# Gated pairwise layer with ELU residual, then top-2 mixture of experts

A Trainium2 kernel in raw Bass, and a series of changes to it. Each change is traced through the code, then its result is given.

The kernel normalises, gates and combines `x`, `z2` and `z3`, adds an ELU residual into `X`, and then sends each row through its two chosen experts. The expert part works on `TILES = 76` tiles of 128 rows: the first `HALF = 38` are gathered from `xrows` and scattered to `brows`, and the other 38 are loaded from `brows` and scattered to the output. A ring of `RING = 8` slots holds the tiles. The scalar engine normalises each tile of the first `HALF` and applies Gelu for every tile, the tensor engine transposes and multiplies, and the vector engine adds biases and weights the result, each running its stages through `tiles` at fixed offsets. Explicit semaphores such as `fxn`, `ftx`, `fxc`, `fad`, `fge`, `fy`, `g_in`, `b_in` and `sct` order the engines and the DMAs.

## The inputs

The reference program's inputs, by name, type and shape:

~~~text
x: float32 [1, 32, 128, 128]
L0_conv_z2: float32 [1, 32, 128, 128]
L0_conv_z3: float32 [1, 32, 128, 128]
L0_conv_ln1_w: float32 [32]
L0_conv_ln1_b: float32 [32]
L0_conv_ln2_w: float32 [32]
L0_conv_ln2_b: float32 [32]
L0_conv_ln3_w: float32 [32]
L0_conv_ln3_b: float32 [32]
L0_conv_ln5_w: float32 [32]
L0_conv_ln5_b: float32 [32]
L0_conv_l1_w: float32 [32, 32]
L0_conv_l1_b: float32 [32]
L0_conv_l2_w: float32 [32, 32]
L0_conv_l2_b: float32 [32]
L0_conv_l3_w: float32 [32, 32]
L0_conv_l3_b: float32 [32]
L0_conv_l4_w: float32 [32, 32]
L0_conv_l4_b: float32 [32]
L0_conv_l5_w: float32 [32, 32]
L0_conv_l5_b: float32 [32]
L0_conv_g1_w: float32 [32, 32]
L0_conv_g1_b: float32 [32]
L0_conv_g2_w: float32 [32, 32]
L0_conv_g2_b: float32 [32]
L0_conv_g3_w: float32 [32, 32]
L0_conv_g3_b: float32 [32]
L0_conv_g4_w: float32 [32, 32]
L0_conv_g4_b: float32 [32]
L0_conv_g5_w: float32 [32, 32]
L0_conv_g5_b: float32 [32]
L0_ffn_W_g: float32 [128, 8]
L0_ffn_w1: float32 [8, 128, 512]
L0_ffn_b1: float32 [8, 512]
L0_ffn_w2: float32 [8, 512, 128]
L0_ffn_b2: float32 [8, 128]
~~~

## The kernel

This version passes the check below. Parts that the changes do not touch are left out, as marked.

~~~python
from contextlib import ExitStack
import concourse.bass as bass
from concourse import mybir
ALU = mybir.AluOpType
ACT = mybir.ActivationFunctionType
F32 = mybir.dt.float32
BF16 = mybir.dt.bfloat16
I32 = mybir.dt.int32
AX = mybir.AxisListType
P = 128
C = 32
Q = P // C
CH = P // Q
NCH = 4
SLOTS = 10
NA = 9
GROUPS = [(0, 5), (5, 7), (7, 9), (9, 10)]
E_ = 8
F = 512
K_ = F // P
TOP = 2
HALF = C + E_ - 2
TILES = 2 * HALF
RING = 8
SIDE = 8
ROW = P + SIDE
WIDE = P + ROW
RS_, BIAS_, P_LO, P_HI, TO_B, TO_OUT = range(6)
NOWHERE = 8000
EPS_C, EPS = 1e-6, 1e-5
def build(nc, x, z2, z3, conv_w, conv_b, ln_p, W_g, w1, b1, w2, b2, out):
    with ExitStack() as ctx:
        def sb(name, shape, dt=F32):
            return ctx.enter_context(nc.sbuf_tensor(name, shape, dt))
        def sem(name):
            return ctx.enter_context(nc.semaphore(name))
        bank = [ctx.enter_context(nc.psum_tensor(f"bank{i}", [P, 512], F32)) for i in range(8)]
        XR = sb("XR", [P, C, ROW])
        X = XR[:, :, SIDE:ROW]
        XRi = XR[:].rearrange("p c w -> p (c w)").bitcast(I32).rearrange("p (c w) -> p c w", c=C)
        Z23 = sb("Z23", [P, 2, C, P])
        Z2, Z3 = Z23[:, 0], Z23[:, 1]
        ZA = sb("ZA", [P, C, P])
        ZB = sb("ZB", [P, C, P])
        ZD = sb("ZD", [P, P, C])
        p2T = sb("p2T", [P, C, P])
        p3T = sb("p3T", [P, C, P])
        z12, z13 = Z2, Z3
        R = sb("R", [P, SLOTS, Q, C])
        RS = sb("RS", [P, SLOTS, Q, C])
        lnp = sb("lnp", [P, 4, 2])
        lnb = sb("lnb", [P, 96])
        braw = sb("braw", [96, C])
        BD = sb("BD", [P, NA, Q, C])
        ldif = sb("ldif", [P, 3])
        blkd = sb("blkd", [P, 3, P])
        ZDf = ZD[:].rearrange("p a b -> p (a b)")
        bsum = ZDf[0:96, 0:P]
        bhi = ZDf[0:96, 2048:2048 + P // 2].bitcast(BF16)
        bmid = ZDf[0:96, 3072:3072 + P // 2].bitcast(BF16)
        BB = sb("BB", [96, P], BF16)
        pick3 = sb("pick3", [96, P], BF16)
        ident = sb("ident", [P, P])
        blk = sb("blk", [P, P])
        cen = sb("cen", [P, P])
        sq = sb("sq", [P, 2, 512])
        sd = sb("sd", [P, 2, 512])
        rn = sb("rn", [P, 2, 512])
        sg = sb("sg", [P, 2, 256])
        epsc = sb("epsc", [P, 1])
        onec = sb("onec", [P, 1])
        bn = sb("bn", [P, C, 6])
        st = sb("st", [P, 8, C])
        mu = sb("mu", [P, P])
        var = sb("var", [P, P])
        rsd = sb("rsd", [P, P])
        sig5 = ZA[:].rearrange("p a b -> p (a b)").rearrange("p (j c) -> p j c", c=C)
        Zt = ZB[:].rearrange("p a b -> p (a b)").rearrange("p (j c) -> p j c", c=C)
        T5 = p2T
        elu_b = p3T[:].rearrange("p a b -> p (a b)")[:, 0:2048].rearrange("p (k n f) -> p k n f", k=2, n=2)
        um, ue = elu_b[:, 0], elu_b[:, 1]
        Z1_ACT = 24
        PIECES = 2
        NZ = 16
        cen_bank = [0, 1, 4, 5, 6, 7]
        proj_bank = [6, 7, 4, 5]
        BIASES = [(5, 7, 6, 0), (7, 9, 6, 256), (9, 10, 7, 0), (4, 5, 7, 128), (0, 4, 5, 0)]
        NORM = [1, 2, 3, 0, 0]
        w1s = Z2.rearrange("p c j -> p (c j)")
        w2s = Z3.rearrange("p c j -> p (c j)")
        b1r = sb("b1r", [E_ * K_, P])
        b1T = sb("b1T", [P, E_ * K_])
        b2s = sb("b2s", [P, E_ * P])
        XT = p2T
        BH = p3T[:].rearrange("p a b -> p (a b)").bitcast(BF16)[:, 0:P * C].rearrange("p (r n) -> p r n", n=C)
        AW = sb("AW", [P, 2, HALF, C], BF16)
        count_r = ZDf.bitcast(BF16)[:, 0:P * C].rearrange("p (r n) -> p r n", n=C)
        wg = sb("wg", [P, E_])
        wg_cen = sb("wg_cen", [P, 32])
        lgT = sb("lgT", [P, 2, 4 * P])
        mean_p = sb("mean_p", [P, P])
        ZAf = ZA[:].rearrange("p a b -> p (a b)")
        rt = ZAf.rearrange("p (k n) -> p k n", k=8)
        te = ZB[:].rearrange("p a b -> p (a b)")[:, 0:TILES * E_].rearrange("p (t e) -> p t e", e=E_)
        rs_ = sb("rs_", [P, 14, C])
        pp = sb("pp", [P, 6, C])
        re_ = sb("re_", [P, 10, TOP, E_])
        ntile = sb("ntile", [P, 2, TOP * E_], I32)
        slot = sb("slot", [P, TOP, C])
        sloti = sb("sloti", [P, 3, C], I32)
        slota = sb("slota", [P, 2, C], BF16)
        cnt = sb("cnt", [P, TOP * E_], BF16)
        lower = sb("lower", [P, P], BF16)
        ones = sb("ones", [P, P], BF16)
        iota_w = sb("iota_w", [P, P])
        iota_p = sb("iota_p", [P, 1])
        cnum = sb("cnum", [P, C], BF16)
        w8 = sb("w8", [P, E_])
        zeros = sb("zeros", [P, TOP * C * E_])
        vt = sb("vt", [P, 3, HALF])
        idx = sb("idx", [P, HALF], I32)
        tef = sb("tef", [P, TILES])
        tile_e = sb("tile_e", [P, TILES], I32)
        XTf = XT[:].rearrange("p c i -> p (c i)")
        xgT = sb("xgT", [P, 2, P])
        yb = sb("yb", [P, 2, P])
# ... lines 127 to 134 left out
        xrows = nc.dram_tensor("xrows", (C * P + 1, ROW), F32)
        brows = nc.dram_tensor("brows", (HALF * P, WIDE), F32)
# ... lines 137 to 142 left out
        s |= {n: sem(n) for n in (
# ... lines 144 to 149 left out
            "t5 t5c t5d cen5 sq5 var5 ln5 rn5 norm5 pr5 u5 um5 ue5 y5 x2 out_done").split()}
        block = ctx.enter_context(nc.Block())
        x_v = x.rearrange("a c i j -> i (a c) j")
        out_rows = out.rearrange("a c i j -> (a c i) j")
        def rsqrt(act, out, v, ready, count, done, before):
            act.wait_ge(s[ready], count)
            act.activation(out, v, ACT.Ln).then_inc(s[done], 1)
            act.wait_ge(s[done], before + 1)
            act.activation(out, out, ACT.Exp, scale=-0.5).then_inc(s[done], 1)
        def z1(eng, a, b, signal):
            eng.wait_ge(s["xrs"], 2)
            for c in range(a, b):
                eng.tensor_scalar(ZA[:, c, :], X[:, c, :], st[:, 2, c:c + 1], st[:, 6, c:c + 1],
                                  ALU.subtract, ALU.mult).then_inc(s[signal], 1)
        T5_DVE = (1, 4)
        def t5_copied(eng, n):
            by_dve = sum(t <= n for t in T5_DVE)
            if n in T5_DVE:
                eng.wait_ge(s["t5d"], by_dve)
            else:
                eng.wait_ge(s["t5c"], n + 1 - by_dve)
        def elu_exp(act, n):
            act.wait_ge(s["um5"], n + 1)
            if n >= 2:
                act.wait_ge(s["y5"], n - 1)
            act.activation(ue[:, n % 2, :], um[:, n % 2, :], ACT.Exp).then_inc(s["ue5"], 1)
        def elu_add(dve, n):
            U = sig5[:, 16 * n:16 * n + 16, :].rearrange("p j c -> p (j c)")
            dve.wait_ge(s["ue5"], n + 1)
            dve.scalar_tensor_tensor(U, ue[:, n % 2, :], -1.0, U, ALU.add, ALU.max).then_inc(s["y5"], 1)
        def x_add(pool, n):
            pool.wait_ge(s["y5"], n + 1)
            xs = X[:, :, 16 * n:16 * n + 16].rearrange("p c j -> p j c")
            pool.tensor_tensor(xs, xs, sig5[:, 16 * n:16 * n + 16, :], ALU.add).then_inc(s["x2"], 1)
        def row_stats(dve, eps, tag, base):
            me, mo, ve, vo = bn[:, :, 1], bn[:, :, 4], bn[:, :, 2], bn[:, :, 5]
            dve.tensor_tensor(st[:, 0, :], me, mo, ALU.add).then_inc(s[tag], 1)
            dve.tensor_tensor(st[:, 1, :], me, mo, ALU.subtract).then_inc(s[tag], 1)
            dve.tensor_tensor(st[:, 3, :], ve, vo, ALU.add).then_inc(s[tag], 1)
            dve.wait_ge(s[tag], base + 3)
            dve.tensor_scalar(st[:, 2, :], st[:, 0, :], 0.5, None, ALU.mult)
            dve.scalar_tensor_tensor(st[:, 4, :], st[:, 1, :], 0.25, st[:, 1, :], ALU.mult, ALU.mult)\
                .then_inc(s[tag], 1)
            dve.tensor_scalar(st[:, 7, :], st[:, 3, :], 1.0 / P, eps, ALU.mult, ALU.add).then_inc(s[tag], 1)
            dve.wait_ge(s[tag], base + 5)
            dve.tensor_tensor(st[:, 5, :], st[:, 7, :], st[:, 4, :], ALU.add).then_inc(s[tag], 1)
        def past(eng, signal, n):
            if n > 0:
                eng.wait_ge(signal, n)
        def load_experts(eng, expert_of, quad):
            _, vals = nc.values_load_multi_w_load_instructions(
                tile_e[0:1, 4 * quad:4 * quad + 4], engines=(eng.engine,), min_val=0, max_val=E_ - 1,
                skip_runtime_bounds_check_because="the table's entries are a count of 0 to 8, cut at 7")
            expert_of[quad] = vals
        def tiles(eng, expert_of, *stages):
            for first in (0, HALF):
                for t in range(first - 3, first + HALF):
                    for quad in range(TILES // 4):
                        if quad not in expert_of and 4 * quad <= t + 3 < 4 * quad + 4:
                            load_experts(eng, expert_of, quad)
                    for stage, ahead in stages:
                        if first <= t + ahead < first + HALF:
                            stage(t + ahead)
        def reused(t):
            return 16 * (t // RING)
        def busy_work(pe, n):
            for _ in range(n):
                pe.matmul(bank[3][:, :], blk[:], RS[:, 0:4].rearrange("p s q c -> p (s q c)"), start=True, stop=True)
        def logits(pe, h):
            pe.wait_ge(s["txlc"], 4 * h + 4)
            for g in range(4):
                c = 16 * h + 4 * g
                mm = pe.matmul(bank[6 + h][32 * g:32 * g + 32, :], wg_cen[:],
                               XT[:, c:c + 4, :].rearrange("p c i -> p (c i)"), start=True, stop=True)
            mm.then_inc(s["lgt"], 1)
        def logits_turned(pe, h):
            pe.wait_ge(s["lgc"], h + 1)
            for v in range(4):
                mm = pe.transpose(bank[1 + h][:, v * P:(v + 1) * P], lgT[:, h, v * P:(v + 1) * P], ident[:])
            mm.then_inc(s["lgx"], 1)
        @block.sync
        def _(sp):
            for h in range(0, C, C // 2):
                for q in range(Q):
                    sp.dma_start(Z2[q * C:(q + 1) * C, h:h + C // 2, :], z2[0, :, q * C + h:q * C + h + C // 2, :])\
                        .then_inc(s["z2b_in" if h else "z2a_in"], 16)
            sp.wait_ge(s["r_zero"], 2)
            for q in range(Q):
                sp.dma_start(R[q * C:(q + 1) * C, :, q, :], conv_w).then_inc(s["diag_in"], 16)
            for q in range(Q):
                sp.dma_start(lnp[q * C:(q + 1) * C, :, :], ln_p).then_inc(s["lnp_in"], 16)
            sp.dma_start(braw[:, :], conv_b[NA, :].partition_broadcast(96)).then_inc(s["braw_in"], 16)
            sp.dma_start(X[:, :, :], x_v).then_inc(s["x_in"], 16)
            for q in range(Q):
                sp.dma_start(Z3[q * C:(q + 1) * C, :, :], z3[0, :, q * C:(q + 1) * C, :]).then_inc(s["z3_in"], 16)
            for q in range(Q):
                sp.dma_start(BD[q * C:(q + 1) * C, :, q, :], conv_b[0:NA, :].partition_broadcast(C))\
                    .then_inc(s["bd_in"], 16)
            sp.dma_start(b1r[:], b1.rearrange("e (k f) -> (e k) f", k=K_)).then_inc(s["b1_in"], 16)
            sp.dma_start(wg[:], W_g).then_inc(s["wg_in"], 16)
            sp.dma_start(b2s[:], b2.rearrange("e h -> (e h)").partition_broadcast(P)).then_inc(s["w_in"], 16)
            sp.wait_ge(s["blank_set"], 3)
            sp.dma_start(brows.ap().rearrange("(t p) w -> p t w", p=P),
                         blank[:].unsqueeze(1).to_broadcast([P, HALF, WIDE])).then_inc(s["blank_out"], 16)
            sp.dma_start(xrows.ap()[C * P:C * P + 1, :], blank[0:1, P:WIDE]).then_inc(s["blank_out"], 16)
            sp.wait_ge(s["ein"], 8)
            sp.dma_start(w1s.rearrange("p (e f) -> p e f", e=E_), w1.rearrange("e h f -> h e f")).then_inc(s["w_in"], 16)
            sp.dma_start(w2s.rearrange("p (e k h) -> p e k h", e=E_, h=P), w2.rearrange("e (k p) h -> p e k h", p=P))\
                .then_inc(s["w_in"], 16)
            sp.wait_ge(s["side_set"], 3)
            sp.wait_ge(s["p_set"], 2)
            sp.wait_ge(s["x2"], 8)
            sp.dma_start(xrows.ap()[0:C * P, :].rearrange("(i c) w -> i (c w)", c=C),
                         XR[:].rearrange("p c w -> p (c w)")).then_inc(s["xr_out"], 16)
            for u in range(RING):
                sp.wait_ge(sct[u], 16 * -(-(HALF - u) // RING))
            for t in range(HALF, TILES):
                if t >= HALF + RING:
                    sp.wait_ge(sct[t % RING], reused(t))
                sp.dma_start(ring[:, t % RING, :], brows.ap()[(t - HALF) * P:(t - HALF + 1) * P, :])\
                    .then_inc(b_in[t % RING], 16)
            for u in range(RING):
                sp.wait_ge(sct[u], 16 * -(-(TILES - u) // RING))
        @block.gpsimd
        def _(pool):
# ... lines 275 to 335 left out
            p1, p2, first_lo, first_hi = rs_[:, 8, :], rs_[:, 9, :], rs_[:, 10, :], rs_[:, 11, :]
            for k, (g, p) in enumerate(((first_lo, p1), (first_hi, p2), (first_hi, p1), (first_lo, p2))):
                pool.tensor_tensor(pp[:, k, :], g, p, ALU.mult).then_inc(s["pg"], 1)
            pool.wait_ge(s["pg"], 4)
            pool.tensor_tensor(XR[:, :, P_LO], pp[:, 0, :], pp[:, 1, :], ALU.add).then_inc(s["p_set"], 1)
            pool.tensor_tensor(XR[:, :, P_HI], pp[:, 2, :], pp[:, 3, :], ALU.add).then_inc(s["p_set"], 1)
            def gather(t):
                if t >= RING:
                    pool.wait_ge(sct[t % RING], reused(t))
                pool.indirect_dma_start(out=ring[:, t % RING, P:WIDE], out_offset=None, in_=xrows.ap(),
                                        in_offset=bass.IndirectOffsetOnAxis(ap=idx[:, t:t + 1], axis=0))\
                    .then_inc(g_in[t % RING], 16)
            def scatter(t):
                pool.wait_ge(s["fy"], t + 1)
                if t < HALF:
                    pool.indirect_dma_start(
                        out=brows.ap(), in_=ring[:, t % RING, :], in_offset=None,
                        out_offset=bass.IndirectOffsetOnAxis(ap=ringi[:, t % RING, P + TO_B:P + TO_B + 1], axis=0),
                        bounds_check=HALF * P - 1, oob_is_err=False).then_inc(sct[t % RING], 16)
                else:
                    pool.indirect_dma_start(
                        out=out_rows, in_=ring[:, t % RING, ROW:WIDE], in_offset=None,
                        out_offset=bass.IndirectOffsetOnAxis(ap=ringi[:, t % RING, P + TO_OUT:P + TO_OUT + 1], axis=0),
                        bounds_check=C * P - 1, oob_is_err=False).then_inc(sct[t % RING], 16)
# ... lines 360 to 362 left out
            for t in range(RING):
                gather(t)
            for t in range(TILES):
                scatter(t)
                if RING <= t + 6 < HALF:
                    gather(t + 6)
        @block.tensor
        def _(pe):
            def centre(g):
                pe.wait_ge(s["z2a_in" if g < 4 else "z2b_in" if g < 8 else "z3_in"], 64)
                if g == 3:
                    pe.wait_ge(s["bsum_set"], 1)
                    pe.wait_ge(s["rs_set"], 5)
                if g >= 6:
                    pe.wait_ge(s["zn"], g - 5)
                pe.matmul(bank[cen_bank[g % 6]][:, :], cen[:], Z23[:, g // 8, 4 * (g % 8):4 * (g % 8) + 4, :]
                          .rearrange("p i j -> p (i j)"), start=True, stop=True).then_inc(s["cenz"], 1)
# ... lines 380 to 384 left out
            pe.wait_ge(s["lnb_set"], 4)
            for n, (a, b, bk, col) in enumerate(BIASES):
                rows, lhsT = (96, lnb[:]) if n == 2 else (P, blkd[:, NORM[n], :])
                pe.matmul(bank[bk][0:rows, col:col + (b - a) * P], lhsT,
# ... lines 389 to 415 left out
            def t1(k):
                pe.wait_ge(s["anorm"], k + 1)
                for h in range(2):
                    n = 2 * k + h
                    if n >= 2:
                        pe.wait_ge(s["t1c" if n % 2 == 0 else "t1d"], n // 2)
                    for v in range(4):
                        j0 = (4 * n + v) * 4
                        mm = pe.transpose(bank[n % 2][:, v * P:(v + 1) * P],
                                          ZD[:, j0:j0 + 4, :].rearrange("p j c -> p (j c)"), ident[:])
                    mm.then_inc(s["t1"], 1)
# ... lines 427 to 473 left out
            def t5(n):
                if n:
                    t5_copied(pe, n - 1)
                else:
                    pe.wait_ge(s["einc"], 8)
                for v in range(4):
                    mm = pe.transpose(bank[0][:, v * P:(v + 1) * P],
                                      Zt[:, 16 * n + 4 * v:16 * n + 4 * v + 4, :].rearrange("p j c -> p (j c)"),
                                      ident[:])
                mm.then_inc(s["t5"], 1)
            def centre5(n):
                t5_copied(pe, n)
                if n >= 3:
                    pe.wait_ge(s["norm5"], n - 2)
                pe.matmul(bank[1 + n % 3][:, :], cen[:], T5[:, 4 * n:4 * n + 4, :].rearrange("p a b -> p (a b)"),
                          start=True, stop=True).then_inc(s["cen5"], 1)
            def var5(n):
                pe.wait_ge(s["sq5"], n + 1)
                if n >= 2:
                    pe.wait_ge(s["ln5"], n - 1)
                pe.matmul(bank[4 + n % 2][:, :], blk[:], sq[:, n % 2, :], start=True, stop=True).then_inc(s["var5"], 1)
            def proj5(n):
                pe.wait_ge(s["norm5"], n + 1)
                if n >= 2:
                    pe.wait_ge(s["u5"], n - 1)
                o = bank[6 + n % 2]
                pe.wait_ge(s["bb_set"], 3)
                pe.matmul(o[:, :], pick3[:], BB[:, :].unsqueeze(1).to_broadcast([96, 4, P]),
                          start=True, stop=False)
                for v in range(4):
                    mm = pe.matmul(o[:, v * P:(v + 1) * P], T5[:, 4 * n + v, :], RS[:, 9].rearrange("p q c -> p (q c)"),
                                   start=False, stop=(v == 3))
                mm.then_inc(s["pr5"], 1)
            for n in range(-2, 9):
                for stage, ahead in ((t5, 2), (centre5, 1), (var5, 0), (proj5, -1)):
                    if 0 <= n + ahead < 8:
                        stage(n + ahead)
            busy_work(pe, 6)
            for n in range(8):
                pe.wait_ge(s["x2"], 8)
                if n >= 2:
                    pe.wait_ge(s["txlc"], n - 1)
                for v in range(4):
                    mm = pe.transpose(bank[4 + n % 2][:, v * P:(v + 1) * P], X[:, 4 * n + v, :], ident[:])
                mm.then_inc(s["txl"], 1)
                if n == 5:
                    logits(pe, 0)
            logits(pe, 1)
            logits_turned(pe, 0)
            logits_turned(pe, 1)
            pe.wait_ge(s["wk"], 1)
            pe.wait_ge(s["mh_set"], 14)
            pe.matmul(bank[7][:, 0:TOP * E_], lower[:], cnt[:], start=True, stop=True)
            pe.matmul(bank[7][:, TOP * E_:2 * TOP * E_], ones[:], cnt[:], start=True, stop=True)\
                .then_inc(s["rank"], 1)
            for n in range(C):
                piece = C // PIECES
                if n % piece == 0:
                    pe.wait_ge(s["aw_set"], n // piece + 1)
                    pe.wait_ge(s["vmm"], 3 * (n // piece + 1))
                mm = pe.matmul(bank[0][:, 0:2 * HALF], BH[:, :, n], AW[:, :, :, n].rearrange("p a t -> p (a t)"),
                               start=(n == 0), stop=(n == C - 1))
            mm.then_inc(s["ve"], 1)
            pe.wait_ge(s["te_set"], 4)
            expert_of = {}
            def x_turn(t):
                if t < HALF:
                    pe.wait_ge(s["fxn"], t + 1)
                else:
                    pe.wait_ge(b_in[t % RING], 16 * ((t - HALF) // RING + 1))
                past(pe, s["fxc"], t - 1)
                pe.transpose(bank[t % 2][:, 0:P], ring[:, t % RING, 0:P], ident[:]).then_inc(s["ftx"], 1)
            def up(n):
                pe.wait_ge(s["fxc"], n + 1)
                past(pe, s["fad"], n - 1)
                pe.wait_ge(s["fw1"], n + 1)
                for k in range(K_):
                    mm = pe.matmul(bank[2 + n % 2][:, k * P:(k + 1) * P], w1t[:, n % 2, k * P:(k + 1) * P],
                                   xgT[:, n % 2, :], start=True, stop=True)
                mm.then_inc(s["fm1"], 1)
            def down(n):
                e = expert_of[n // 4][n % 4]
                pe.wait_ge(s["fge"], n + 1)
                past(pe, s["fyb"], n - 1)
                for k in range(K_):
                    mm = pe.matmul(bank[6 + n % 2][:, 0:P], hg[:, n % 2, k * P:(k + 1) * P],
                                   w2s[:, bass.ds(e * F + k * P, P)], start=(k == 0), stop=(k == K_ - 1))
                mm.then_inc(s["fm2"], 1)
            tiles(pe, expert_of, (x_turn, 2), (up, 1), (down, 0))
        @block.scalar
        def _(act):
            act.preload_act_table_set("natural_log_exp_and_others")
            act.wait_ge(s["mh_set"], 7)
            def square(g):
                act.wait_ge(s["cenz"], g + 1)
                if g >= 2:
                    act.wait_ge(s["varz"], g - 1)
                act.activation(sq[:, g % 2, :], bank[cen_bank[g % 6]][:, :], ACT.Square).then_inc(s["sqz"], 1)
            square(0)
            for g in range(NZ):
                if g + 1 < NZ:
                    square(g + 1)
                act.wait_ge(s["varz"], g + 1)
                if g >= 2:
                    act.wait_ge(s["zn"], g - 1)
                act.activation(sd[:, g % 2, :], bank[2 + g % 2][:, :], ACT.Ln, bias=epsc[:, 0:1])\
                    .then_inc(s["lnz"], 1)
                act.wait_ge(s["lnz"], g + 1)
                act.activation(rn[:, g % 2, :], sd[:, g % 2, :], ACT.Exp, scale=-0.5).then_inc(s["rnz"], 1)
                if g == 10:
                    rsqrt(act, st[:, 6, :], st[:, 5, :], "xst", 6, "xrs", 0)
            def sigma(tag, m, before):
                act.wait_ge(s["pr" + tag], m + 1)
                if m >= 2:
                    act.wait_ge(s["gate" + tag], m - 1)
                elif before:
                    act.wait_ge(s["gate2"], 15 + m)
                act.activation(sg[:, m % 2, :].rearrange("p (h n) -> p h n", h=2),
                               bank[proj_bank[m % 4]][:].rearrange("p (h t n) -> p h t n", h=2, t=2)[:, :, 1, :],
                               ACT.Sigmoid).then_inc(s["sg" + tag], 1)
            def t1_copy(n):
                act.wait_ge(s["t1"], n + 1)
                act.activation(ZB[:, 4 * n:4 * n + 4, :].rearrange("p a b -> p (a b)"), bank[n % 2][:, :], ACT.Copy,
                               bias=1.0)\
                    .then_inc(s["t1c"], 1)
# ... lines 599 to 634 left out
            def tz_copy(n):
                act.wait_ge(s["tz"], n + 1)
                act.activation(ZDf[:, 512 * n:512 * n + 512], bank[n % 2][:, :], ACT.Copy).then_inc(s["tzc"], 1)
            def z_copy(n):
                act.wait_ge(s["ein"], n + 1)
                act.activation(Zt[:, :, 4 * n:4 * n + 4].rearrange("p j c -> p c j"),
                               bank[4 + n % 4][:, :].rearrange("p (c j) -> p c j", c=4), ACT.Copy).then_inc(s["einc"], 1)
            for n in range(-2, 8):
                if n < 6 and n % 2 == 0:
                    tz_copy(n + 2)
                if n >= 0:
                    z_copy(n)
            def t5_copy(n):
                if n in T5_DVE:
                    return
                act.wait_ge(s["t5"], n + 1)
                act.activation(T5[:, 4 * n:4 * n + 4, :].rearrange("p a b -> p (a b)"), bank[0][:, :],
                               ACT.Copy).then_inc(s["t5c"], 1)
            def square5(n):
                act.wait_ge(s["cen5"], n + 1)
                if n >= 2:
                    act.wait_ge(s["var5"], n - 1)
                act.activation(sq[:, n % 2, :], bank[1 + n % 3][:, :], ACT.Square).then_inc(s["sq5"], 1)
            def rsqrt5(n):
                act.wait_ge(s["var5"], n + 1)
                if n >= 2:
                    act.wait_ge(s["norm5"], n - 1)
                act.activation(sd[:, n % 2, :], bank[4 + n % 2][:, :], ACT.Ln, bias=epsc[:, 0:1]).then_inc(s["ln5"], 1)
                act.wait_ge(s["ln5"], n + 1)
                act.activation(rn[:, n % 2, :], sd[:, n % 2, :], ACT.Exp, scale=-0.5).then_inc(s["rn5"], 1)
            act.preload_act_table_set("natural_log_exp_and_others")
            for n in range(-2, 10):
                for stage, ahead in ((t5_copy, 2), (square5, 1), (rsqrt5, 0)):
                    if 0 <= n + ahead < 8:
                        stage(n + ahead)
                if 0 <= n - 2 < 8:
                    elu_exp(act, n - 2)
            def logits_copy(h):
                act.wait_ge(s["lgt"], h + 1)
                act.activation(lgT[:, h, :], bank[6 + h][:, :], ACT.Copy).then_inc(s["lgc"], 1)
            for n in range(8):
                act.wait_ge(s["txl"], n + 1)
                act.activation(XT[:, 4 * n:4 * n + 4, :].rearrange("p a b -> p (a b)"), bank[4 + n % 2][:, :],
                               ACT.Copy).then_inc(s["txlc"], 1)
                if n == 6:
                    logits_copy(0)
            logits_copy(1)
            rsqrt(act, st[:, 6, :], st[:, 5, :], "tst", 6, "trs", 0)
            act.wait_ge(s["ds"], 1)
            act.activation(rt[:, 6, 0:C * E_], rt[:, 5, 0:C * E_], ACT.Exp).then_inc(s["rex"], 1)
            act.wait_ge(s["ep2"], 1)
            act.activation(rs_[:, 7, :], rs_[:, 6, :], ACT.Exp).then_inc(s["ep2"], 1)
            for g in range(PIECES):
                n = slice(g * C // PIECES, (g + 1) * C // PIECES)
                act.wait_ge(s["vmm"], 3 * g + 1)
                act.activation(AW[:, 1, :, n], in_tile[:, :, n], ACT.Copy, scale=iota_p[:, 0:1])\
                    .then_inc(s["aw_set"], 1)
            act.preload_act_table_set("gelu_and_others")
            act.wait_ge(s["te_set"], 4)
            act.wait_ge(s["w_in"], 48)
            expert_of = {}
            def gelu(n):
                act.wait_ge(s["fad"], n + 1)
                past(act, s["fm2"], n - 1)
                act.activation(hg[:, n % 2, :], hs[:, n % 2, :], ACT.Gelu).then_inc(s["fge"], 1)
            def w1_copy(n):
                e = expert_of[n // 4][n % 4]
                past(act, s["fm1"], n - 1)
                act.activation(w1t[:, n % 2, :], w1s[:, bass.ds(e * F, F)], ACT.Copy).then_inc(s["fw1"], 1)
            def x_normed(t):
                if t < HALF:
                    x = ring[:, t % RING, :]
                    act.wait_ge(g_in[t % RING], 16 * (t // RING + 1))
                    act.activation(x[:, 0:P], x[:, ROW:WIDE], ACT.Identity, scale=x[:, P + RS_:P + RS_ + 1],
                                   bias=x[:, P + BIAS_:P + BIAS_ + 1]).then_inc(s["fxn"], 1)
            tiles(act, expert_of, (w1_copy, 2), (x_normed, 3), (gelu, 1))
        @block.vector
        def _(dve):
            dve.memset(R[:], 0.0).then_inc(s["r_zero"], 1)
            dve.memset(wg_cen[:], 0.0).then_inc(s["wgz"], 1)
            dve.memset(BD[:], 0.0).then_inc(s["r_zero"], 1)
            dve.memset(pick3[:], 0.0).then_inc(s["mh_set"], 1)
            dve.memset(epsc[:], EPS).then_inc(s["mh_set"], 1)
            dve.memset(BB[:], 0.0).then_inc(s["mh_set"], 1)
            dve.memset(ones[:], 1.0).then_inc(s["mh_set"], 1)
            dve.memset(zeros[:], 0.0).then_inc(s["mh_set"], 1)
            dve.memset(mean_p[:], 1.0 / P).then_inc(s["mh_set"], 1)
            dve.memset(blk[:], 0.0).then_inc(s["mh_set"], 1)
            dve.wait_ge(s["mh_set"], 7)
            for k in range(3):
                dve.memset(pick3[32 * k:32 * k + 1, :], 1.0).then_inc(s["mh_set"], 1)
            for q in range(Q):
                d = slice(q * C, (q + 1) * C)
                dve.memset(blk[d, d], 1.0 / C).then_inc(s["mh_set"], 1)
            dve.wait_ge(s["ones_set"], 2)
            dve.wait_ge(s["mh_set"], 10 + Q)
            dve.tensor_tensor(cen[:], ident[:], blk[:], ALU.subtract).then_inc(s["consts"], 1)
            dve.wait_ge(s["lnp_in"], 64)
            dve.tensor_copy(lnb[:], lnp[:, 3, 1:2].to_broadcast([P, 96])).then_inc(s["lnb_set"], 1)
            dve.tensor_tensor(ldif[:], lnp[:, 0:3, 1], lnp[:, 0:3, 0], ALU.subtract).then_inc(s["bd_set"], 1)
            dve.wait_ge(s["bd_set"], 1)
            for g in range(3):
                dve.tensor_scalar(blkd[:, g, :], blk[:], ldif[:, g:g + 1], None, ALU.mult).then_inc(s["lnb_set"], 1)
            dve.wait_ge(s["diag_in"], 64)
            dve.tensor_scalar(RS[:, NA], R[:, NA], lnp[:, 3, 0:1], None, ALU.mult).then_inc(s["rs_set"], 1)
            dve.wait_ge(s["braw_in"], 16)
            for n, (a, b, bk, col) in enumerate(BIASES):
                dve.wait_ge(s["bias_mm"], (2, 2, 4, 4, 5)[n])
                prod = bank[bk][0:96 if n == 2 else P, col:col + (b - a) * P]
                if n == 2:
                    dve.tensor_tensor(bsum.rearrange("p (q c) -> p q c", c=C), prod.rearrange("p (q c) -> p q c", c=C),
                                      braw[:].unsqueeze(1).to_broadcast([96, Q, C]), ALU.add).then_inc(s["bsum_set"], 1)
                else:
                    dve.scalar_tensor_tensor(RS[:, a:b], R[:, a:b], lnp[:, NORM[n], 0:1],
                                             prod.rearrange("p (s q c) -> p s q c", q=Q, c=C), ALU.mult, ALU.add)\
                        .then_inc(s["rs_set"], 1)
            for g in range(NZ):
# ... lines 752 to 779 left out
            def gate(dst, tag, m):
                dve.wait_ge(s["sg" + tag], m + 1)
                dve.tensor_tensor(
                    dst[:].rearrange("p c (q i) -> p i q c", q=Q)[:, 2 * m:2 * m + 2],
                    bank[proj_bank[m % 4]][:, :].rearrange("p (h t q c) -> p h t q c", h=2, t=2, q=Q)[:, :, 0],
                    sg[:, m % 2, :].rearrange("p (h q c) -> p h q c", h=2, q=Q), ALU.mult)\
                    .then_inc(s["gate" + tag], 1)
# ... lines 787 to 826 left out
            def norm5(n):
                dve.wait_ge(s["rn5"], n + 1)
                dve.tensor_tensor(T5[:, 4 * n:4 * n + 4, :].rearrange("p a b -> p (a b)"), bank[1 + n % 3][:, :],
                                  rn[:, n % 2, :], ALU.mult).then_inc(s["norm5"], 1)
            def elu_u(n):
                dve.wait_ge(s["pr5"], n + 1)
                if n >= 2:
                    dve.wait_ge(s["ue5"], n - 1)
                dve.wait_ge(s["g5s"], 8)
                U = sig5[:, 16 * n:16 * n + 16, :].rearrange("p j c -> p (j c)")
                dve.tensor_tensor(U, bank[6 + n % 2][:, :], U, ALU.mult).then_inc(s["u5"], 1)
                dve.wait_ge(s["u5"], n + 1)
                dve.tensor_scalar(um[:, n % 2, :], U, 0.0, None, ALU.min).then_inc(s["um5"], 1)
# ... lines 840 to 860 left out
            def step(ins):
                ins.then_inc(s["rt_"], 1)
                done[0] += 1
                dve.wait_ge(s["rt_"], done[0])
            def ce(k):
                return rt[:, k, 0:C * E_].rearrange("p (c e) -> p c e", e=E_)
            def over_e(v):
                return v.unsqueeze(2).to_broadcast([P, C, E_])
            def over_c(v):
                return v.unsqueeze(1).to_broadcast([P, C, E_])
            def kec(k):
                return rt[:, k, :].rearrange("p (k e c) -> p k e c", k=TOP, e=E_)
# ... lines 873 to 875 left out
            for h in range(2):
                L = bank[1 + h][:, :].rearrange("p (v g e) -> p g v e", v=4, g=4)[:, :, :, 0:E_]
# ... lines 878 to 943 left out
                    step(dve.tensor_copy(slota[:], sloti[:, 1:3, :]))
                else:
                    dve.tensor_copy(XRi[:, :, TO_B], slot[:, 1, :]).then_inc(s["side_set"], 1)
            dve.wait_ge(s["ep2"], 2)
            dve.tensor_tensor(p2, rs_[:, 7, :], p1, ALU.mult).then_inc(s["ep2"], 1)
            def same(out, what, count, n):
                return dve.tensor_tensor(out, what.unsqueeze(1).to_broadcast([P, count, n]),
                                         count_r[:, 0:count, 0:n], ALU.is_equal)
            dve.wait_ge(s["count_set"], 1)
            for g in range(PIECES):
                n = slice(g * C // PIECES, (g + 1) * C // PIECES)
                same(in_tile[:, :, n], slota[:, 0, n], HALF, C // PIECES).then_inc(s["vmm"], 1)
                same(BH[:, :, n], slota[:, 1, n], P, C // PIECES).then_inc(s["vmm"], 1)
                dve.wait_ge(s["vmm"], 3 * g + 1)
                dve.tensor_tensor(AW[:, 0, :, n], in_tile[:, :, n],
                                  cnum[:, n].unsqueeze(1).to_broadcast([P, HALF, C // PIECES]), ALU.mult)\
                    .then_inc(s["vmm"], 1)
            for k in range(TOP):
                dve.tensor_tensor(te[:, k * HALF:(k + 1) * HALF, :],
                                  re_[:, 1, k, :].unsqueeze(1).to_broadcast([P, HALF, E_]),
                                  iota_w[:, 0:HALF].unsqueeze(2).to_broadcast([P, HALF, E_]), ALU.is_le)\
                    .then_inc(s["te_set"], 1)
            dve.wait_ge(s["te_set"], 2)
            dve.tensor_reduce(tef[:], te, AX.X, ALU.add).then_inc(s["te_set"], 1)
            dve.wait_ge(s["te_set"], 3)
            dve.tensor_scalar(tile_e[:], tef[:], float(E_ - 1), None, ALU.min).then_inc(s["te_set"], 1)
            dve.wait_ge(s["ve"], 1)
            dve.tensor_scalar(vt[:, 0, :], bank[0][:, 0:HALF], 1.0, float(C * P + 1), ALU.is_lt, ALU.mult)\
                .then_inc(s["idx_set"], 1)
            step(dve.tensor_scalar(vt[:, 1, :], bank[0][:, HALF:2 * HALF], float(C), -1.0, ALU.mult, ALU.add))
            dve.tensor_tensor(vt[:, 2, :], bank[0][:, 0:HALF], vt[:, 1, :], ALU.add).then_inc(s["idx_set"], 1)
            dve.wait_ge(s["idx_set"], 2)
            dve.tensor_tensor(idx[:], vt[:, 2, :], vt[:, 0, :], ALU.add).then_inc(s["idx_set"], 1)
            dve.wait_ge(s["w_in"], 48)
            dve.wait_ge(s["te_set"], 4)
            expert_of = {}
            def x_copy(n):
                dve.wait_ge(s["ftx"], n + 1)
                past(dve, s["fm1"], n - 1)
                dve.tensor_copy(xgT[:, n % 2, :], bank[n % 2][:, 0:P]).then_inc(s["fxc"], 1)
            def add_b1(n):
                e = expert_of[n // 4][n % 4]
                dve.wait_ge(s["fm1"], n + 1)
                past(dve, s["fge"], n - 1)
                dve.tensor_tensor(hs[:, n % 2, :].rearrange("p (k t) -> p k t", k=K_),
                                  bank[2 + n % 2][:, :].rearrange("p (k t) -> p k t", k=K_),
                                  b1T[:, bass.ds(e * K_, K_)].unsqueeze(2).to_broadcast([P, K_, P]), ALU.add)\
                    .then_inc(s["fad"], 1)
            def add_b2(n):
                e = expert_of[n // 4][n % 4]
                dve.wait_ge(s["fm2"], n + 1)
                past(dve, s["fy"], n - 1)
                dve.tensor_tensor(yb[:, n % 2, :], bank[6 + n % 2][:, 0:P], b2s[:, bass.ds(e * P, P)], ALU.add)\
                    .then_inc(s["fyb"], 1)
                x = ring[:, n % RING, :]
                p = P + (P_LO if n < HALF else P_HI)
                dve.wait_ge(s["fyb"], n + 1)
                dve.scalar_tensor_tensor(x[:, ROW:WIDE], yb[:, n % 2, :], x[:, p:p + 1], x[:, ROW:WIDE],
                                         ALU.mult, ALU.add).then_inc(s["fy"], 1)
            tiles(dve, expert_of, (x_copy, 2), (add_b1, 1), (add_b2, 0))
def kernel(**inputs):
    import numpy as np
    import concourse.bacc as _bacc
    from concourse.bass_utils import run_bass_kernel_spmd as _run
    c = {k[8:]: np.asarray(v) for k, v in inputs.items() if k.startswith("L0_conv_")}
    names = ["l1", "g1", "l2", "g2", "g5", "l3", "g3", "l4", "g4", "l5"]
    arrays = {
        "x": np.asarray(inputs["x"]), "z2": c["z2"], "z3": c["z3"],
        "conv_w": np.stack([c[n + "_w"] for n in names], axis=1),
        "conv_b": np.stack([c[n + "_b"] for n in names]),
        "ln_p": np.stack([np.stack([c[f"ln{i}_w"], c[f"ln{i}_b"]], axis=1) for i in (1, 2, 3, 5)], axis=1),
    }
    for n in ("W_g", "w1", "b1", "w2", "b2"):
        arrays[n] = np.asarray(inputs["L0_ffn_" + n])
    nc = _bacc.Bacc("TRN2", target_bir_lowering=False, num_devices=1)
    feeds, args = {}, []
    for name, a in arrays.items():
        a = np.ascontiguousarray(a)
        feeds[f"in_{name}"] = a
        args.append(nc.dram_tensor(f"in_{name}", a.shape, mybir.dt.from_np(a.dtype), kind="ExternalInput").ap())
    args.append(nc.dram_tensor("out", (1, C, P, P), F32, kind="ExternalOutput").ap())
    build(nc, *args)
    r = _run(nc, [feeds], core_ids=[0])
    return r.results[0]["out"]
~~~

## The check

Each version is built for the chip and then run in the instruction-level simulator with its race detector on. The run must end, and the outputs must be finite and agree with the reference within bounds. A version can fail by a data race (a PSUM bank conflict among them), a semaphore race, a deadlock, NaN or inf, wrong values, a read of memory that it has not written, or a refusal by the build. The simulator fills memory that was never written with NaN and refuses most reads of bytes that still belong to an earlier tile.

## Change 1, to the kernel above

~~~diff
--- before.py
+++ after.py
@@ -200,16 +200,16 @@
             _, vals = nc.values_load_multi_w_load_instructions(
                 tile_e[0:1, 4 * quad:4 * quad + 4], engines=(eng.engine,), min_val=0, max_val=E_ - 1,
                 skip_runtime_bounds_check_because="the table's entries are a count of 0 to 8, cut at 7")
-            expert_of[quad] = vals
+            for n, v in enumerate(vals):
+                expert_of[4 * quad + n] = v
         def tiles(eng, expert_of, *stages):
-            for first in (0, HALF):
-                for t in range(first - 3, first + HALF):
-                    for quad in range(TILES // 4):
-                        if quad not in expert_of and 4 * quad <= t + 3 < 4 * quad + 4:
-                            load_experts(eng, expert_of, quad)
-                    for stage, ahead in stages:
-                        if first <= t + ahead < first + HALF:
-                            stage(t + ahead)
+            load_experts(eng, expert_of, 0)
+            for t in range(-2, TILES):
+                if t >= 0 and t % 4 == 1 and t // 4 + 1 < TILES // 4:
+                    load_experts(eng, expert_of, t // 4 + 1)
+                for stage, ahead in stages:
+                    if 0 <= t + ahead < TILES:
+                        stage(t + ahead)
         def reused(t):
             return 16 * (t // RING)
         def busy_work(pe, n):
@@ -552,7 +552,7 @@
                                    xgT[:, n % 2, :], start=True, stop=True)
                 mm.then_inc(s["fm1"], 1)
             def down(n):
-                e = expert_of[n // 4][n % 4]
+                e = expert_of[n]
                 pe.wait_ge(s["fge"], n + 1)
                 past(pe, s["fyb"], n - 1)
                 for k in range(K_):
@@ -698,7 +698,7 @@
                 past(act, s["fm2"], n - 1)
                 act.activation(hg[:, n % 2, :], hs[:, n % 2, :], ACT.Gelu).then_inc(s["fge"], 1)
             def w1_copy(n):
-                e = expert_of[n // 4][n % 4]
+                e = expert_of[n]
                 past(act, s["fm1"], n - 1)
                 act.activation(w1t[:, n % 2, :], w1s[:, bass.ds(e * F, F)], ACT.Copy).then_inc(s["fw1"], 1)
             def x_normed(t):
@@ -707,6 +707,7 @@
                     act.wait_ge(g_in[t % RING], 16 * (t // RING + 1))
                     act.activation(x[:, 0:P], x[:, ROW:WIDE], ACT.Identity, scale=x[:, P + RS_:P + RS_ + 1],
                                    bias=x[:, P + BIAS_:P + BIAS_ + 1]).then_inc(s["fxn"], 1)
+            x_normed(0)
             tiles(act, expert_of, (w1_copy, 2), (x_normed, 3), (gelu, 1))
         @block.vector
         def _(dve):
@@ -982,7 +983,7 @@
                 past(dve, s["fm1"], n - 1)
                 dve.tensor_copy(xgT[:, n % 2, :], bank[n % 2][:, 0:P]).then_inc(s["fxc"], 1)
             def add_b1(n):
-                e = expert_of[n // 4][n % 4]
+                e = expert_of[n]
                 dve.wait_ge(s["fm1"], n + 1)
                 past(dve, s["fge"], n - 1)
                 dve.tensor_tensor(hs[:, n % 2, :].rearrange("p (k t) -> p k t", k=K_),
@@ -990,7 +991,7 @@
                                   b1T[:, bass.ds(e * K_, K_)].unsqueeze(2).to_broadcast([P, K_, P]), ALU.add)\
                     .then_inc(s["fad"], 1)
             def add_b2(n):
-                e = expert_of[n // 4][n % 4]
+                e = expert_of[n]
                 dve.wait_ge(s["fm2"], n + 1)
                 past(dve, s["fy"], n - 1)
                 dve.tensor_tensor(yb[:, n % 2, :], bank[6 + n % 2][:, 0:P], b2s[:, bass.ds(e * P, P)], ALU.add)\
~~~

The change makes `tiles` one loop over all `TILES`, keys `expert_of` by tile, and calls `x_normed(0)` ahead of the scalar engine's loop. Two things are to be checked: whether `expert_of[n]` is filled on each engine before a stage reads it, and whether the `b_in` wait of `x_turn(HALF)` depends on no work that the tensor engine issues after it.

Each engine loads quad 0 before its loop, and at `t = 4m + 1` it loads quad m + 1, which holds tiles 4m + 4 to 4m + 7. The earliest reader is `w1_copy`, two tiles ahead, so it reads tile 4m + 4 at `t = 4m + 2`. Quad 18, the last, is loaded at `t = 69`. Every `expert_of[n]` is filled in time.

At `t = 36` the tensor engine issues `x_turn(38)`, then `up(37)`, then `down(36)`. `x_turn(38)` waits for `b_in[6]` at 16, which the sync engine's load of tile 38 gives. Ahead of that load, the sync engine waits for `sct[4]` at 16 × 5 = 80, and the fifth 16 comes from `scatter(36)`.

`scatter(36)` waits for `fy` at 37, which `add_b2(36)` gives. On the vector engine `x_copy(38)` stands ahead of it in the same trip and waits for `ftx` at 39, which `x_turn(38)` gives. `add_b2(36)` also needs `down(36)`, queued behind `x_turn(38)`. Tensor, sync, GpSimd and vector engines thus wait in a circle, and the run cannot end.

Verdict: it deadlocks.

Result: the version deadlocked.

~~~text
DeadlockException: Deadlock detected!
simulate(): machine quiescent with 5 timeline(s) still parked — deadlock:
  Core 0: PL waits for DVE, DVE waits for PE, PE waits for SP, SP waits for PL.
  Core 0: PL is stuck at I-577 (RegisterMove, just before kernel.py:351): fy (Sem171) is 36 and must be >= 37. DVE I-8085 (TensorScalarPtr, kernel.py:1002) would add 1, but comes 8 instructions after I-8064, where DVE is stuck; 39 more instructions would add to it.
  Core 0: DVE is stuck at I-8064 (EventSemaphore, just before kernel.py:984): ftx (Sem162) is 38 and must be >= 39. PE I-3209 (Matmult, kernel.py:545) would add 1, but comes 1 instruction after I-3208, where PE is stuck; 37 more instructions would add to it.
[cut]
~~~

## Change 2, to the kernel above

~~~diff
--- before.py
+++ after.py
@@ -34,7 +34,8 @@
             return ctx.enter_context(nc.sbuf_tensor(name, shape, dt))
         def sem(name):
             return ctx.enter_context(nc.semaphore(name))
-        bank = [ctx.enter_context(nc.psum_tensor(f"bank{i}", [P, 512], F32)) for i in range(8)]
+        banks = ctx.enter_context(nc.psum_tensor("bank", [P, 8 * 512], F32))
+        bank = [banks[:, 512 * i:512 * i + 512] for i in range(8)]
         XR = sb("XR", [P, C, ROW])
         X = XR[:, :, SIDE:ROW]
         XRi = XR[:].rearrange("p c w -> p (c w)").bitcast(I32).rearrange("p (c w) -> p c w", c=C)
~~~

The change replaces the eight PSUM tensors `bank0` to `bank7` by one tensor, `banks`, and makes `bank` a list of 512-column slices of it. Two things are to be checked: whether each slice covers exactly one 2 KiB PSUM bank, and whether every use of `bank[i]`, with its indexing and `rearrange`, addresses the same elements through a slice as through a tensor.

`banks` is `[P, 8 * 512]` in F32, so it takes 4096 × 4 = 16,384 bytes per partition. The Trainium skill's page "PSUM — Partial Sum Buffer" gives a partition eight banks of 2 KiB, so the tensor fills PSUM and starts at bank 0. Slice i covers bytes 2048i to 2048i + 2047. Each slice is exactly bank i, and a `start=True` matmul clears the written-bits of that bank alone.

A slice keeps dimension 0 as the 128 partitions; the step between them is one row, now of 4096 elements, and the 512 columns stay contiguous. Further indexing counts from the slice's start: `bank[7][:, TOP * E_:2 * TOP * E_]` is columns 16 to 31 of bank 7, and the widest entry of `BIASES`, `(0, 4, 5, 0)`, covers columns 0 to 511 of bank 5. The printed `rearrange` calls keep `p` apart and split only columns, as in `"p (h t q c) -> p h t q c"` with 2 × 2 × 4 × 32 = 512. Indexing a slice again is already done with `X = XR[:, :, SIDE:ROW]` and `X[:, c, :]`. The same elements are addressed, under the same waits.

Verdict: it passes the check.

Result: the version passed the check.

## Change 3, to the kernel above

~~~diff
--- before.py
+++ after.py
@@ -203,7 +203,7 @@
             expert_of[quad] = vals
         def tiles(eng, expert_of, *stages):
             for first in (0, HALF):
-                for t in range(first - 3, first + HALF):
+                for t in range(first - 2, first + HALF):
                     for quad in range(TILES // 4):
                         if quad not in expert_of and 4 * quad <= t + 3 < 4 * quad + 4:
                             load_experts(eng, expert_of, quad)
~~~

The change starts the inner loop of `tiles` at `first - 2` instead of `first - 3` for every engine that calls it. Two things are to be checked: whether every quad of `expert_of` is loaded before a stage reads it, and whether `x_normed` runs for every tile below `HALF`, so that the `fxn` counts awaited by `x_turn` are reached and stand for the right tiles.

The load test is `4 * quad <= t + 3 < 4 * quad + 4`, and it stands before the stages of each trip. At `t = -2` the value of `t + 3` is 1, which loads quad 0. Any later quad q is loaded at `t = 4q - 3`, at least one trip before `w1_copy`, the earliest reader at offset 2, asks for tile 4q. Every quad is there in time.

`x_normed` has offset 3, so tile 0 belongs to `t = -3`, which the loop no longer visits. The scalar engine's first normalisation is `x_normed(1)`, and its `fxn` increment brings the count to 1. `x_turn(0)` waits for `fxn` at 1, so it passes and transposes `ring[:, 0, 0:P]` into `bank[0]`.

`gather(0)` wrote only columns `P:WIDE` of that slot. The next normalisation into it, `x_normed(8)`, needs `gather(8)`, which waits for `scatter(0)`, which itself depends on `x_turn(0)`. The simulator holds the unwritten columns as NaN, and they fill `bank[0][:, 0:P]`. A second fault lies at the end: only 37 increments are made, while `x_turn(37)` waits for 38. Tile 0 is met first.

Verdict: it produces NaN or inf.

Result: the version produced NaN or inf.

~~~text
NonfiniteError: bank0 has 16384 nan elements, 100%
~~~
